# A change to a kernel

A Trainium2 kernel in Tile for eight cores. Each change is traced through the code before it is run; then its result is given, and at the end why.

## The reference

~~~python
import numpy as np
import jax
import jax.numpy as jnp
def _softmax(x, axis=-1):
    return jax.nn.softmax(x, axis=axis)
def _gelu(x):
    return jax.nn.gelu(x, approximate=True)
def _silu(x):
    return jax.nn.silu(x)
def _sigmoid(x):
    return jax.nn.sigmoid(x)
def _layernorm(x, axis=-1, eps=1e-05):
    m = jnp.mean(x, axis=axis, keepdims=True)
    v = jnp.var(x, axis=axis, keepdims=True)
    return (x - m) / jnp.sqrt(v + eps)
def _scatter_add(tgt, idx, src, axis=0):
    return tgt.at[idx].add(src)
def _segment_sum(src, seg, n):
    return jax.ops.segment_sum(src, seg, n)
kernel_name = 'mk_seq_preln_d1_jaxref_r4_37a244'
def setup_float32(seed: int=0):
    np.random.seed(seed)
    _w = jnp.asarray
    def _L0_attn_setup():
        import jax, jax.numpy as jnp
        import numpy as np
        EPS = 1e-06
        def _feature_map(x):
            return jax.nn.elu(x) + 1.0
        key = jax.random.key(0)
        ks = jax.random.split(key, 4)
        B, L, C = (4, 2048, 256)
        s = 1.0 / np.sqrt(C)
        x = jax.random.normal(ks[0], (B, L, C), dtype=jnp.float32)
        Wq = jax.random.normal(ks[1], (C, C), dtype=jnp.float32) * s
        Wk = jax.random.normal(ks[2], (C, C), dtype=jnp.float32) * s
        Wv = jax.random.normal(ks[3], (C, C), dtype=jnp.float32) * s
        bq = jnp.zeros((C,), jnp.float32)
        bk = jnp.zeros((C,), jnp.float32)
        bv = jnp.zeros((C,), jnp.float32)
        return {'x': x, 'Wq': Wq, 'bq': bq, 'Wk': Wk, 'bk': bk, 'Wv': Wv, 'bv': bv}
    _L0_attn_in = _L0_attn_setup()
    def _L0_ffn_setup():
        import jax, jax.numpy as jnp
        import numpy as np
        D_MODEL = 256
        NUM_EXPERTS = 8
        HIDDEN = 1024
        TOP_K = 2
        key = jax.random.key(0)
        ks = jax.random.split(key, 6)
        x = jax.random.normal(ks[0], (2, 256, D_MODEL), dtype=jnp.float32)
        gate_w = jax.random.normal(ks[1], (NUM_EXPERTS, D_MODEL), dtype=jnp.float32) * (1.0 / np.sqrt(D_MODEL))
        w1 = jax.random.normal(ks[2], (NUM_EXPERTS, HIDDEN, D_MODEL), dtype=jnp.float32) * (1.0 / np.sqrt(D_MODEL))
        b1 = jax.random.normal(ks[3], (NUM_EXPERTS, HIDDEN), dtype=jnp.float32) * 0.01
        w2 = jax.random.normal(ks[4], (NUM_EXPERTS, D_MODEL, HIDDEN), dtype=jnp.float32) * (1.0 / np.sqrt(HIDDEN))
        b2 = jax.random.normal(ks[5], (NUM_EXPERTS, D_MODEL), dtype=jnp.float32) * 0.01
        return {'x': x, 'gate_w': gate_w, 'w1': w1, 'b1': b1, 'w2': w2, 'b2': b2}
    _L0_ffn_in = _L0_ffn_setup()
    _d = {'L0_attn_x': _L0_attn_in['x'], 'L0_attn_Wq': _L0_attn_in['Wq'], 'L0_attn_bq': _L0_attn_in['bq'], 'L0_attn_Wk': _L0_attn_in['Wk'], 'L0_attn_bk': _L0_attn_in['bk'], 'L0_attn_Wv': _L0_attn_in['Wv'], 'L0_attn_bv': _L0_attn_in['bv'], 'L0_ffn_gate_w': _L0_ffn_in['gate_w'], 'L0_ffn_w1': _L0_ffn_in['w1'], 'L0_ffn_b1': _L0_ffn_in['b1'], 'L0_ffn_w2': _L0_ffn_in['w2'], 'L0_ffn_b2': _L0_ffn_in['b2']}
    _x0 = _d['L0_attn_x']
    _d['L0_attn_x'] = jax.random.normal(jax.random.fold_in(jax.random.key(0), 1), (1, 4096, 256), dtype=_x0.dtype)
    del _x0
    return _d
def reference_float32(L0_attn_x, L0_attn_Wq, L0_attn_bq, L0_attn_Wk, L0_attn_bk, L0_attn_Wv, L0_attn_bv, L0_ffn_gate_w, L0_ffn_w1, L0_ffn_b1, L0_ffn_w2, L0_ffn_b2):
    def _L0_attn_ref(x, Wq, bq, Wk, bk, Wv, bv):
        import jax, jax.numpy as jnp
        import numpy as np
        EPS = 1e-06
        def _feature_map(x):
            return jax.nn.elu(x) + 1.0
        B, L, C = x.shape
        H = 8
        D = C // H
        q = x @ Wq + bq
        k = x @ Wk + bk
        v = x @ Wv + bv
        q = q.reshape(B, L, H, D)
        k = k.reshape(B, L, H, D)
        v = v.reshape(B, L, H, D)
        Q = _feature_map(q)
        K = _feature_map(k)
        v_len = jnp.asarray(L, v.dtype)
        v_scaled = v / v_len
        KV = jnp.einsum('nshd,nshv->nhdv', K, v_scaled)
        Z = 1.0 / (jnp.einsum('nlhd,nhd->nlh', Q, K.sum(axis=1)) + EPS)
        out = jnp.einsum('nlhd,nhdv,nlh->nlhv', Q, KV, Z) * v_len
        return out.reshape(B, L, C)
    def _L0_ffn_ref(x, gate_w, w1, b1, w2, b2):
        import jax, jax.numpy as jnp
        import numpy as np
        D_MODEL = 256
        NUM_EXPERTS = 8
        HIDDEN = 1024
        TOP_K = 2
        B, S, D = x.shape
        xf = x.reshape(-1, D)
        T = xf.shape[0]
        gate_logits = xf @ gate_w.T
        gate_probs = jax.nn.softmax(gate_logits, axis=-1)
        topk_scores, topk_idx = jax.lax.top_k(gate_probs, TOP_K)
        topk_scores = topk_scores / jnp.sum(topk_scores, axis=-1, keepdims=True)
        combine = jnp.zeros((T, NUM_EXPERTS), dtype=x.dtype)
        combine = combine.at[jnp.arange(T)[:, None], topk_idx].set(topk_scores)
        h = jax.nn.relu(jnp.einsum('td,ehd->teh', xf, w1) + b1)
        expert_out = jnp.einsum('teh,edh->ted', h, w2) + b2
        out = jnp.einsum('ted,te->td', expert_out, combine)
        return out.reshape(B, S, D)
    x = L0_attn_x
    x = x + _L0_attn_ref(_layernorm(x, axis=-1), L0_attn_Wq, L0_attn_bq, L0_attn_Wk, L0_attn_bk, L0_attn_Wv, L0_attn_bv)
    x = x + _L0_ffn_ref(_layernorm(x, axis=-1), L0_ffn_gate_w, L0_ffn_w1, L0_ffn_b1, L0_ffn_w2, L0_ffn_b2)
    return x
_drawn_inputs = setup_float32
def setup_float32(seed=0):
    import zlib
    import numpy as np
    out = dict(_drawn_inputs(seed))
    spreads = {'L0_attn_bq': (0.0, 0.8), 'L0_attn_bk': (0.0, 0.8), 'L0_attn_bv': (0.0, 0.1)}
    factors = {'L0_attn_Wq': 2.801, 'L0_ffn_b1': 8.0, 'L0_ffn_b2': 8.0}
    for name, (base, spread) in spreads.items():
        noise = np.random.default_rng([zlib.crc32(name.encode()), seed]).standard_normal(out[name].shape)
        drawn = base * np.exp(spread * noise) if base else spread * noise
        out[name] = jnp.asarray(drawn.astype(out[name].dtype))
    for name, factor in factors.items():
        out[name] = (out[name] * factor).astype(out[name].dtype)
    return out
def setup_inputs():
    return {k: jnp.asarray(v).astype(jnp.bfloat16) for k, v in setup_float32(0).items()}
def reference(**inputs):
    out = reference_float32(**{k: v.astype(jnp.float32) for k, v in inputs.items()})
    return jax.tree.map(lambda v: v.astype(jnp.bfloat16), out)
~~~

## The kernel

This version passes the check below.

~~~python
import ml_dtypes
import numpy as np
from concourse import mybir
import concourse.bass as bass
from concourse.libnrt import PhysicalAddress, get_dma_mask_from_physical, logical_to_physical_core_id
BF = mybir.dt.bfloat16
F16 = mybir.dt.float16
F32 = mybir.dt.float32
I32 = mybir.dt.int32
U32 = mybir.dt.uint32
ACT = mybir.ActivationFunctionType
ALU = mybir.AluOpType
ET = mybir.EngineType
AX = mybir.AxisListType
G8 = [list(range(8))]
NE = 8
def input_shard_spec():
    c = ("core_a", "core_b", "hbm")
    return {
        "L0_attn_x": (None, c, None),
        "L0_ffn_w1": (c, None, None),
        "L0_ffn_w2": (c, None, None),
    }
def kernel(tc, ins, outs):
    nc = tc.nc
    x = ins["L0_attn_x"]
    out = outs[0]
    with (
        tc.sbuf_pool(name="cst", bufs=1) as cp,
        tc.sbuf_pool(name="ovl", bufs=1) as op,
        tc.psum_pool(name="gen", bufs=6) as gp,
        tc.psum_pool(name="acc", bufs=1) as qp,
    ):
        def bank(dt=F32):
            t = gp.tile([128, 512 if dt == F32 else 1024], dt, name="bank", tag="bank")
            return t
        top = [0]
        def early(name, shape, dt):
            n = 4 if dt == F32 else 2
            for d in shape[1:]:
                n *= d
            t = op.tile(shape, dt, name=name, offset=top[0])
            top[0] += (n + 31) // 32 * 32
            assert top[0] <= 32768
            return t
        RB = 65536
        RC = RB + 16384
        manual = tc.manual_schedule()
        manual.__enter__()
        xs = early("xs", [128, 4, 256], BF)
        ones = cp.tile([128, 128], BF, name="ones")
        nc.vector.memset(ones[:], 1.0)
        wkv = early("wkv", [128, 2, 512], BF)
        w1s = op.tile([128, 8, 256], BF, name="w1s", offset=RB)
        wq = early("wq", [128, 2, 256], BF)
        rows = cp.tile([96, 128], BF, name="rows")
        w2s = op.tile([128, 2, 1024], BF, name="w2s", offset=RB + 4096)
        bkv = cp.tile([128, 512], BF, name="bkv")
        bqr = cp.tile([128, 256], BF, name="bqr")
        two = cp.tile([128, 128], BF, name="two")
        ones = cp.tile([128, 128], BF, name="ones")
        nc.vector.memset(ones[:], 1.0)
        nc.vector.memset(bkv[:], 0.0)
        nc.vector.memset(bkv[0:2, 0:256], 1.0)
        nc.vector.memset(bqr[:], 0.0)
        nc.vector.memset(bqr[0:2, :], 1.0)
        nc.vector.memset(two[:], 0.0)
        nc.vector.memset(two[0:2, :], 1.0)
        xv = x[0].rearrange("(p i) d -> p i d", p=128)
        w1v = ins["L0_ffn_w1"][0].rearrange("(n p) d -> p n d", p=128)
        nc.sync.dma_start(out=xs[:, 0:2, :], in_=xv[:, 0:2, :])
        nc.scalar.dma_start(out=xs[:, 2:4, :], in_=xv[:, 2:4, :])
        nc.scalar.preload_act_table_set("natural_log_exp_and_others")
        nc.scalar.dma_start(out=bkv[0:1, 0:256], in_=ins["L0_attn_bk"][:].unsqueeze(0))
        nc.scalar.dma_start(out=bkv[0:1, 256:512], in_=ins["L0_attn_bv"][:].unsqueeze(0))
        nc.scalar.dma_start(out=bqr[0:1, :], in_=ins["L0_attn_bq"][:].unsqueeze(0))
        nc.sync.dma_start(out=wkv[:, :, 0:256], in_=ins["L0_attn_Wk"].rearrange("(k p) c -> p k c", p=128))
        nc.sync.dma_start(out=wkv[:, :, 256:512], in_=ins["L0_attn_Wv"].rearrange("(k p) c -> p k c", p=128))
        nc.sync.dma_start(out=w1s[:, 0:2, :], in_=w1v[:, 0:2, :])
        nc.sync.dma_start(out=wq[:], in_=ins["L0_attn_Wq"].rearrange("(k p) c -> p k c", p=128))
        nc.sync.dma_start(out=w2s[:], in_=ins["L0_ffn_w2"][0].rearrange("(m p) h -> p m h", p=128))
        nc.sync.dma_start(out=w1s[:, 2:8, :], in_=w1v[:, 2:8, :])
        nc.sync.dma_start(out=rows[80:96, :], in_=ins["L0_ffn_gate_w"].rearrange("e (j p) -> (e j) p", p=128))
        nc.sync.dma_start(out=rows[0:64, :], in_=ins["L0_ffn_b1"].rearrange("e (j p) -> (e j) p", p=128))
        nc.sync.dma_start(out=rows[64:80, :], in_=ins["L0_ffn_b2"].rearrange("e (j p) -> (e j) p", p=128))
        one = ones[:]
        eps = cp.tile([128, 1], F32, name="eps")
        nc.vector.memset(eps[:], 1e-5)
        neg1 = cp.tile([128, 1], F32, name="neg1")
        nc.vector.memset(neg1[:], -1.0)
        dif = cp.tile([128, 128], F32, name="dif")
        nc.gpsimd.iota(dif[:], [[1, 128]], base=0, channel_multiplier=-1, allow_small_or_imprecise_dtypes=True)
        ident = cp.tile([128, 128], BF, name="ident")
        nc.vector.tensor_scalar(out=ident[:], in0=dif[:], scalar1=0.0, scalar2=None, op0=ALU.is_equal)
        upper = cp.tile([128, 128], BF, name="upper")
        nc.vector.tensor_scalar(out=upper[:], in0=dif[:], scalar1=0.0, scalar2=None, op0=ALU.is_gt)
        vaug = early("vaug", [128, 4, 8, 33], BF)
        nc.vector.memset(vaug[:, :, :, 32:33], 1.0)
        epr = cp.tile([128, 8, 33], BF, name="epr")
        hi = float(np.asarray(1e-6 / 128, dtype=ml_dtypes.bfloat16))
        nc.gpsimd.memset(epr[:], 0.0)
        nc.gpsimd.memset(epr[0:64, :, 32:33], hi)
        nc.gpsimd.memset(epr[64:128, :, 32:33], (1e-6 - 64 * hi) / 64)
        hdif = cp.tile([128, 4], F32, name="hdif")
        nc.gpsimd.iota(hdif[:], [[-32, 4]], base=0, channel_multiplier=1, allow_small_or_imprecise_dtypes=True)
        hge = cp.tile([128, 4], F32, name="hge")
        nc.vector.tensor_scalar(out=hge[:], in0=hdif[:], scalar1=0.0, scalar2=None, op0=ALU.is_ge)
        hmask = cp.tile([128, 4], F32, name="hmask")
        nc.vector.scalar_tensor_tensor(out=hmask[:], in0=hdif[:], scalar=32.0, in1=hge[:], op0=ALU.is_lt, op1=ALU.mult)
        iota8 = cp.tile([128, 8], F32, name="iota8")
        nc.gpsimd.iota(iota8[:], [[1, 8]], base=0, channel_multiplier=0, allow_small_or_imprecise_dtypes=True)
        iota1 = cp.tile([128, 512], F16, name="iota1")
        nc.gpsimd.iota(iota1[:], [[1, 512]], base=1, channel_multiplier=0, allow_small_or_imprecise_dtypes=True)
        sid = cp.tile([128, 8], F32, name="sid")
        nc.gpsimd.iota(sid[:], [[128, 8]], base=0, channel_multiplier=1, allow_small_or_imprecise_dtypes=True)
        pm = [op.tile([128, 4, 512], BF, name=f"pm{e}", offset=32768 + 4096 * e) for e in range(NE)]
        def clear(*es):
            for e in es:
                nc.gpsimd.memset(pm[e][:].rearrange("p i c -> p (i c)").bitcast(F32), 0.0)
        clear(0, 1)
        pmx = cp.tile([128, 4, 1536], BF, name="pmx")
        cum = cp.tile([128, 9], F32, name="cum")
        nc.gpsimd.memset(cum[:, 0:1], 0.0)
        zer = cp.tile([128, 8], F32, name="zer")
        wte = cp.tile([128, 4, 10], BF, name="wte")
        nc.gpsimd.iota(wte[:, :, 8], [[0, 4]], base=1, channel_multiplier=1, allow_small_or_imprecise_dtypes=True)
        nc.gpsimd.iota(wte[:, :, 9], [[128, 4]], base=0, channel_multiplier=0, allow_small_or_imprecise_dtypes=True)
        nc.gpsimd.memset(zer[:], 0.0)
        ypsum = [qp.tile([128, 512], F32, name=f"ypsum{m}") for m in range(2)]
        wide = ones[:].unsqueeze(1).to_broadcast([128, 4, 128])
        for u in range(7):
            nc.tensor.matmul(ypsum[u % 2][:].rearrange("p (a c) -> p a c", a=4), lhsT=one, rhs=wide, start=True, stop=True)
        def rstd(out, tmp, var):
            nc.scalar.activation(out=tmp, in_=var, func=ACT.Ln, bias=eps[:])
            nc.scalar.activation(out=out, in_=tmp, func=ACT.Exp, scale=-0.5)
        st = cp.tile([128, 4, 6], F32, name="st")
        mv = cp.tile([128, 4, 2], F32, name="mv")
        lnv = cp.tile([128, 4], F32, name="lnv")
        rs = cp.tile([128, 4], F32, name="rs")
        xn = early("xn", [128, 4, 256], BF)
        xnt = early("xnt", [128, 2, 512], BF)
        tbs = [bank(BF) for _ in range(2)]
        kps = [bank() for _ in range(2)]
        vps = [bank() for _ in range(2)]
        for b in range(2):
            for i in (2 * b, 2 * b + 1):
                nc.vector.bn_stats(out=st[:, i, :], in_=xs[:, i, :])
            for i in (2 * b, 2 * b + 1):
                nc.vector.bn_aggr(out=mv[:, i, :], in_=st[:, i, :])
        w1o = [op.tile([128, 512], BF, name=f"w1o{q}", offset=RB + 8192 + 1024 * q) for q in range(4)]
        w2o = op.tile([128, 2048], BF, name="w2o", offset=RB + 12288)
        rstd(rs[:, 0:2], lnv[:, 0:2], mv[:, 0:2, 1])
        def bias(ts, b, c):
            nc.tensor.matmul(ts[b][:].rearrange("p (i c) -> p i c", i=2), lhsT=two[:], rhs=bkv[:, c:c + 256].unsqueeze(1).to_broadcast([128, 2, 256]), start=True, stop=False, skip_group_check=True)
        def project(ts, b, c):
            for u in range(2):
                for k in range(2):
                    nc.tensor.matmul(ts[b][:, u * 256:(u + 1) * 256], lhsT=xnt[:, k, b * 256 + u * 128:b * 256 + (u + 1) * 128], rhs=wkv[:, k, c:c + 256], start=False, stop=(k == 1), skip_group_check=True)
        def turn_xn(b):
            for u in range(2):
                for k in range(2):
                    nc.tensor.transpose(tbs[b][:, k * 256 + u * 128:k * 256 + u * 128 + 128], xn[:, 2 * b + u, k * 128:(k + 1) * 128], ident[:])
        bias(kps, 0, 0)
        bias(kps, 1, 0)
        rstd(rs[:, 2:4], lnv[:, 2:4], mv[:, 2:4, 1])
        ex = [early(f"ex{b}", [128, 512], BF) for b in range(2)]
        kf = early("kf", [128, 4, 256], BF)
        for i in range(4):
            nc.vector.tensor_scalar(out=xn[:, i, :], in0=xs[:, i, :], scalar1=mv[:, i, 0:1], scalar2=rs[:, i:i + 1], op0=ALU.subtract, op1=ALU.mult)
        turn_xn(0)
        bias(vps, 0, 256)
        turn_xn(1)
        bias(vps, 1, 256)
        for b in range(2):
            src = tbs[b][:, 0:512].rearrange("p (k t) -> p k t", k=2)
            dst = xnt[:, :, b * 256:(b + 1) * 256]
            if b == 0:
                nc.scalar.activation(out=dst, in_=src, func=ACT.Copy)
            else:
                nc.vector.tensor_copy(out=dst, in_=src)
        for k in range(2):
            for j in range(2):
                nc.tensor.matmul(ypsum[0][:, k * 256 + j * 128:k * 256 + (j + 1) * 128], lhsT=w1s[:, j, k * 128:(k + 1) * 128], rhs=ident[:], start=True, stop=True)
        nc.vector.tensor_copy(out=w1o[0][:], in_=ypsum[0][:])
        kvg = early("kvg", [128, 8, 66], F32)
        w1g = [cp.tile([128, 8, 512], BF, name=f"w1g{q}") for q in range(4)]
        w2g = [cp.tile([128, 8, 1024], BF, name=f"w2g{b}") for b in range(2)]
        coll = tc.collective(replica_groups=G8, shared_outs=[kvg[:], *[w[:] for w in w1g + w2g]], sems=7)
        cc = coll.__enter__()
        incs = {}
        def send(n, dst, src):
            incs[n] = (cc.sems[n], cc.remote_dma_broadcast_einops(dst, src, remote_sem=cc.sems[n], repeat="R p f -> S p R f"), dst)
        def recv(n):
            sem, inc, dst = incs[n]
            cc.wait_inc(sem, inc, acquire=[dst])
        send(1, w1g[0][:], w1o[0][:])
        clear(2, 3, 4, 5)
        for ts, c in ((kps, 0), (vps, 256)):
            for b in range(2):
                project(ts, b, c)
        for b in range(2):
            nc.scalar.activation(out=ex[b][:], in_=kps[b][:], func=ACT.Exp, bias=neg1[:])
            nc.vector.scalar_tensor_tensor(out=kf[:, 2 * b:2 * b + 2, :].rearrange("p i c -> p (i c)"), in0=ex[b][:], scalar=1.0, in1=kps[b][:], op0=ALU.min, op1=ALU.max)
        for b in range(2):
            nc.scalar.activation(out=vaug[:, 2 * b:2 * b + 2, :, 0:32], in_=vps[b][:].rearrange("p (i h c) -> p i h c", i=2, h=8), func=ACT.Copy)
        qf = [early(f"qf{h}", [128, 512], BF) for h in range(2)]
        exq = [early(f"exq{hh}", [128, 512], BF) for hh in range(2)]
        qps = []
        def query(hh):
            ps = bank()
            qps.append(ps)
            nc.tensor.matmul(ps[:].rearrange("p (a c) -> p a c", a=4), lhsT=bqr[:, hh * 128:(hh + 1) * 128], rhs=wide, start=True, stop=False)
            for k in range(2):
                nc.tensor.matmul(ps[:], lhsT=wq[:, k, hh * 128:(hh + 1) * 128], rhs=xnt[:, k, :], start=False, stop=(k == 1))
            nc.scalar.activation(out=exq[hh][:], in_=ps[:], func=ACT.Exp, bias=neg1[:])
        query(0)
        kvp = ypsum[1]
        for i in range(4):
            for hh in range(2):
                nc.tensor.matmul(kvp[:, hh * 256:hh * 256 + 132], lhsT=kf[:, i, hh * 128:(hh + 1) * 128], rhs=vaug[:, i, 4 * hh:4 * hh + 4, :].rearrange("p h c -> p (h c)"), start=(i == 0 and hh == 0), stop=(i == 3), skip_group_check=True)
        query(1)
        kvc = cp.tile([128, 2, 33], F32, name="kvc")
        kvv = kvp[:].rearrange("p (h c) -> p h c", h=2)
        for b in range(4):
            nc.vector.tensor_copy(out=kvc[32 * b:32 * b + 32, :, :], in_=kvv[32 * b:32 * b + 32, :, 33 * b:33 * b + 33])
        send(0, kvg[:], kvc[:].rearrange("p h c -> p (h c)"))
        def turn_w1(q, copy):
            ps = bank(BF)
            for k in range(2):
                for j in range(2):
                    nc.tensor.transpose(ps[:, k * 256 + j * 128:k * 256 + (j + 1) * 128], w1s[:, 2 * q + j, k * 128:(k + 1) * 128], ident[:])
            copy(w1o[q][:], ps[:, 0:512])
            send(1 + q, w1g[q][:], w1o[q][:])
        def act_copy(out, in_):
            nc.scalar.activation(out=out, in_=in_, func=ACT.Copy)
        def dve_copy(out, in_):
            nc.vector.tensor_copy(out=out, in_=in_)
        nc.vector.scalar_tensor_tensor(out=qf[0][:], in0=exq[0][:], scalar=1.0, in1=qps[0][:], op0=ALU.min, op1=ALU.max)
        turn_w1(1, dve_copy)
        turn_w1(2, act_copy)
        nc.vector.scalar_tensor_tensor(out=qf[1][:], in0=exq[1][:], scalar=1.0, in1=qps[1][:], op0=ALU.min, op1=ALU.max)
        turn_w1(3, act_copy)
        ps = bank(BF)
        nc.tensor.transpose(ps[:, 0:96], rows[:], ident[0:96, 0:96])
        smf = cp.tile([128, 96], F32, name="smf")
        gt = cp.tile([128, 2, 8], BF, name="gt")
        nc.vector.tensor_copy(out=gt[:], in_=ps[:, 80:96].rearrange("p (e k) -> p k e", k=2))
        nc.vector.tensor_copy(out=smf[:], in_=ps[:, 0:96])
        def turn_w2(q, n):
            ps = bank(BF)
            for j in range(n):
                for m in range(2):
                    c = j * 256 + m * 128
                    nc.tensor.transpose(ps[:, c:c + 128], w2s[:, m, (2 * q + j) * 128:(2 * q + j + 1) * 128], ident[:])
            return ps[:, 0:256 * n]
        tb = bank(BF)
        for i in range(4):
            for k in range(2):
                nc.tensor.transpose(tb[:, k * 512 + i * 128:k * 512 + i * 128 + 128], xs[:, i, k * 128:(k + 1) * 128], ident[:])
        xt = early("xt", [128, 2, 512], BF)
        act_copy(xt[:].rearrange("p k t -> p (k t)"), tb[:])
        act_copy(w2o[:, 0:1024], turn_w2(0, 4))
        send(5, w2g[0][:], w2o[:, 0:1024])
        sgp = bank()
        for k in range(2):
            nc.tensor.matmul(sgp[:, 0:8], lhsT=one, rhs=gt[:, k, :], start=(k == 0), stop=(k == 1))
        aps = [bank() for _ in range(4)]
        for ps in aps:
            nc.tensor.matmul(ps[:, 0:264], lhsT=one, rhs=epr[:].rearrange("p h c -> p (h c)"), start=True, stop=False, skip_group_check=True)
        recv(0)
        gps = ypsum
        kvs = cp.tile([128, 66], F32, name="kvs")
        nc.vector.tensor_reduce(out=kvs[:], in_=kvg[:].rearrange("p r c -> p c r"), axis=AX.X, op=ALU.add)
        bd = cp.tile([128, 2, 4, 33], BF, name="bd")
        nc.vector.tensor_tensor(
            out=bd[:],
            in0=kvs[:].rearrange("p (h c) -> p h c", h=2).unsqueeze(2).to_broadcast([128, 2, 4, 33]),
            in1=hmask[:].unsqueeze(1).unsqueeze(3).to_broadcast([128, 2, 4, 33]),
            op=ALU.mult,
        )
        gc = cp.tile([128, 2, 8], F32, name="gc")
        gs = cp.tile([128, 2, 2, 8], BF, name="gs")
        for k in range(2):
            nc.vector.scalar_tensor_tensor(out=gc[:, k, :], in0=sgp[:, 0:8], scalar=-1.0 / 256.0, in1=gt[:, k, :], op0=ALU.mult, op1=ALU.add)
        nc.vector.tensor_copy(out=gs[:, 0, :, :], in_=gc[:])
        nc.vector.tensor_tensor(out=gs[:, 1, :, :], in0=gc[:], in1=gs[:, 0, :, :], op=ALU.subtract)
        attn = early("attn", [128, 4, 256], BF)
        x1 = cp.tile([128, 4, 256], F32, name="x1")
        rden = cp.tile([128, 4, 8], F32, name="rden")
        at = early("at", [128, 2, 512], BF)
        st2 = cp.tile([128, 4, 6], F32, name="st2")
        mv2 = cp.tile([128, 4, 2], F32, name="mv2")
        mx = cp.tile([128, 4, 8], F32, name="mx")
        ix = cp.tile([128, 4, 8], U32, name="ix")
        def attend(i):
            for hh in range(2):
                nc.tensor.matmul(aps[i][:, hh * 132:(hh + 1) * 132], lhsT=qf[hh][:, i * 128:(i + 1) * 128], rhs=bd[:, hh, :, :].rearrange("p b c -> p (b c)"), start=False, stop=True, skip_group_check=True)
        def invert(i):
            den = aps[i][:, 0:264].rearrange("p (h c) -> p h c", c=33)[:, :, 32]
            if i < 2:
                nc.vector.reciprocal(out=rden[:, i, :], in_=den)
            else:
                nc.scalar.activation(out=rden[:, i, :], in_=den, func=ACT.Ln)
        def normal(i):
            pv = aps[i][:, 0:264].rearrange("p (h c) -> p h c", c=33)
            nc.vector.tensor_tensor(out=attn[:, i, :].rearrange("p (h c) -> p h c", c=32), in0=pv[:, :, 0:32], in1=rden[:, i, :].unsqueeze(2).to_broadcast([128, 8, 32]), op=ALU.mult)
            (nc.vector if i == 3 else nc.gpsimd).tensor_tensor(out=x1[:, i, :], in0=xs[:, i, :], in1=attn[:, i, :], op=ALU.add)
        def stats2(i):
            nc.vector.bn_stats(out=st2[:, i, :], in_=x1[:, i, :])
            nc.vector.bn_aggr(out=mv2[:, i, :], in_=st2[:, i, :])
        sq = cp.tile([128, 256], F32, name="sq")
        sums = cp.tile([128, 2, 2], F32, name="sums")
        m2 = cp.tile([128, 2], F32, name="m2")
        def sums2(i):
            nc.scalar.activation(out=sq[:], in_=x1[:, i, :], func=ACT.Copy, accum_out=sums[:, 0, i - 2:i - 1])
            nc.scalar.activation(out=sq[:], in_=x1[:, i, :], func=ACT.Square, accum_out=sums[:, 1, i - 2:i - 1])
        def gate(i):
            tb = bank(BF)
            for k in range(2):
                nc.tensor.transpose(tb[:, k * 128:k * 128 + 128], attn[:, i, k * 128:(k + 1) * 128], ident[:])
            nc.scalar.activation(out=at[:, :, i * 128:(i + 1) * 128], in_=tb[:, 0:256].rearrange("p (k t) -> p k t", k=2), func=ACT.Copy)
        def gate1(i):
            for k in range(2):
                for c in range(2):
                    nc.tensor.matmul(gps[i // 2][:, (i % 2) * 8:(i % 2) * 8 + 8], lhsT=at[:, k, i * 128:(i + 1) * 128], rhs=gs[:, c, k, :], start=False, stop=(k == 1 and c == 1), skip_group_check=True)
        def top2(b):
            for u in range(2):
                nc.vector.max(out=mx[:, 2 * b + u, :], in_=gps[b][:, u * 8:(u + 1) * 8])
            for u in range(2):
                nc.vector.max_index(out=ix[:, 2 * b + u, :], in_max=mx[:, 2 * b + u, :], in_values=gps[b][:, u * 8:(u + 1) * 8])
        for i in range(4):
            attend(i)
        def gate0():
            for i in range(4):
                for k in range(2):
                    for c in range(2):
                        nc.tensor.matmul(gps[i // 2][:, (i % 2) * 8:(i % 2 + 1) * 8], lhsT=xt[:, k, i * 128:(i + 1) * 128], rhs=gs[:, c, k, :], start=(i % 2 == 0 and k == 0 and c == 0), stop=False, skip_group_check=True)
        gate0()
        scratch = bank()
        def fill(n):
            for _ in range(n):
                nc.tensor.matmul(scratch[:].rearrange("p (a c) -> p a c", a=4), lhsT=one, rhs=wide, start=True, stop=True)
        fill(1)
        for i in range(4):
            invert(i)
        nc.scalar.activation(out=rden[:, 2:4, :], in_=rden[:, 2:4, :], func=ACT.Exp, scale=-1.0)
        for i in range(4):
            normal(i)
        clear(6, 7)
        gate(0)
        gate(1)
        gate1(0)
        gate(2)
        gate(3)
        gate1(1)
        fill(1)
        gate1(2)
        gate1(3)
        sums2(3)
        sums2(2)
        stats2(0)
        top2(0)
        top2(1)
        sel = cp.tile([128, 4, 2, 8], BF, name="sel")
        nc.vector.tensor_tensor(out=sel[:], in0=iota8[:].unsqueeze(1).unsqueeze(1).to_broadcast([128, 4, 2, 8]), in1=ix[:, :, 0:2].unsqueeze(3).to_broadcast([128, 4, 2, 8]), op=ALU.is_equal)
        ss = cp.tile([128, 4, 8], BF, name="ss")
        nc.vector.tensor_tensor(out=ss[:], in0=sel[:, :, 0, :], in1=sel[:, :, 1, :], op=ALU.add)
        fill(4)
        rk = bank()
        nc.tensor.matmul(rk[:, 0:32], lhsT=upper[:], rhs=ss[:].rearrange("p i e -> p (i e)"), start=True, stop=False, skip_group_check=True)
        for i in range(4):
            nc.tensor.matmul(rk[:, (i + 1) * 8:40].rearrange("p (i e) -> p i e", e=8), lhsT=one, rhs=ss[:, i:i + 1, :].to_broadcast([128, 4 - i, 8]), start=False, stop=(i == 3), skip_group_check=True)
        t2 = [turn_w2(2, 2), turn_w2(3, 2)]
        scratch = bank()
        fill(5)
        stats2(1)
        dl = cp.tile([128, 4], F32, name="dl")
        lnv2 = cp.tile([128, 4], F32, name="lnv2")
        rs2 = cp.tile([128, 4], F32, name="rs2")
        rsel = cp.tile([128, 4, 8], F32, name="rsel")
        nc.vector.scalar_tensor_tensor(out=m2[:], in0=sums[:, 0, :], scalar=1.0 / 65536.0, in1=sums[:, 0, :], op0=ALU.mult, op1=ALU.mult)
        nc.vector.scalar_tensor_tensor(out=mv2[:, 2:4, 1], in0=sums[:, 1, :], scalar=1.0 / 256.0, in1=m2[:], op0=ALU.mult, op1=ALU.subtract)
        nc.vector.scalar_tensor_tensor(out=rsel[:], in0=rk[:, 0:32].rearrange("p (i e) -> p i e", e=8), scalar=1.0, in1=ss[:], op0=ALU.add, op1=ALU.mult)
        nc.vector.tensor_scalar(out=mv2[:, 2:4, 0], in0=sums[:, 0, :], scalar1=1.0 / 256.0, scalar2=None, op0=ALU.mult)
        nc.vector.tensor_tensor_scan(out=cum[:, 1:9], data0=rk[:, 32:40], data1=zer[:], initial=0.0, op0=ALU.add, op1=ALU.add)
        cnt = cp.tile([128, 16], I32, name="cnt")
        nc.vector.tensor_scalar(out=cnt[:, 0:8], in0=rk[:, 32:40], scalar1=1.0, scalar2=None, op0=ALU.max)
        nc.vector.tensor_copy(out=cnt[:, 8:16], in_=cum[:, 0:8])
        rstd(rs2[:], lnv2[:], mv2[:, :, 1])
        xn2 = [cp.tile([128, 256], BF, name=f"xn2_{i}") for i in range(4)]
        nmr = cp.tile([128, 4], F32, name="nmr")
        dls = cp.tile([128, 4], F32, name="dls")
        e21 = cp.tile([128, 4], F32, name="e21")
        def onehot0(i):
            w = 128 * (i + 1)
            nc.vector.tensor_scalar(out=pm[0][:, i, 0:w], in0=iota1[:, 0:w], scalar1=rsel[:, i, 0:1], scalar2=None, op0=ALU.is_equal)
        onehot0(0)
        onehot0(1)
        nc.vector.scalar_tensor_tensor(out=nmr[:], in0=mv2[:, :, 0], scalar=-1.0, in1=rs2[:], op0=ALU.mult, op1=ALU.mult)
        for i in range(2):
            nc.scalar.activation(out=xn2[i][:], in_=x1[:, i, :], func=ACT.Identity, bias=nmr[:, i:i + 1], scale=rs2[:, i:i + 1])
        act_copy(w2o[:, 1024:1536], t2[0])
        onehot0(2)
        onehot0(3)
        for i in (2, 3):
            nc.vector.tensor_scalar(out=xn2[i][:], in0=x1[:, i, :], scalar1=mv2[:, i, 0:1], scalar2=rs2[:, i:i + 1], op0=ALU.subtract, op1=ALU.mult)
        engs = (ET.PE, ET.Activation, ET.DVE)
        eng = {ET.PE: nc.tensor, ET.Activation: nc.scalar, ET.DVE: nc.vector}
        why = "counts are sums of 512 zeros and ones"
        sr = {}
        _, ns = nc.values_load_multi_w_load_instructions(cnt[0:1, 0:8], engines=engs, min_val=1, max_val=512, skip_runtime_bounds_check_because=why)
        for en in engs:
            for g in range(2):
                for e in range(4 * g, 4 * g + 4):
                    sr[en, e] = eng[en].shape_register(e)
                eng[en].move_shape([sr[en, e] for e in range(4 * g, 4 * g + 4)], [[(1, ns[e])] for e in range(4 * g, 4 * g + 4)])
        _, offr = nc.values_load_multi_w_load_instructions(cnt[0:1, 8:16], engines=(ET.Activation, ET.DVE, ET.Pool), min_val=0, max_val=1024, skip_runtime_bounds_check_because=why)
        def pe(ap, e):
            return ap.shape_from_register(sr[ET.PE, e])
        def ac(ap, e):
            return ap.shape_from_register(sr[ET.Activation, e])
        def dv(ap, e):
            return ap.shape_from_register(sr[ET.DVE, e])
        for q in range(4):
            recv(1 + q)
        def onehot(e):
            for i in range(4 if e else 0):
                nc.vector.tensor_scalar(out=dv(pm[e][:, i, :], e), in0=dv(iota1[:], e), scalar1=rsel[:, i, e:e + 1], scalar2=None, op0=ALU.is_equal)
            nc.gpsimd.tensor_copy(out=pmx[:, :, bass.ds(offr[e], 512)], in_=pm[e][:])
        xg = cp.tile([128, 2, NE, 512], BF, name="xg")
        hs = [op.tile([128, 8, 512], BF, name=f"h{e}", offset=8192 * e if e < 6 else RC + 8192 * (e - 6)) for e in range(NE)]
        def gather(e):
            for m in range(2):
                ps = ypsum[m]
                for i in range(4):
                    nc.tensor.matmul(pe(ps[:], e), lhsT=xn2[i][:, m * 128:(m + 1) * 128], rhs=pe(pm[e][:, i, :], e), start=(i == 0), stop=(i == 3))
                nc.scalar.activation(out=ac(xg[:, m, e, :], e), in_=ac(ps[:], e), func=ACT.Copy)
        def layer1(e):
            h = hs[e]
            for j in range(8):
                if j == 4 and e == 0:
                    gather(1)
                ps = bank()
                for k in range(2):
                    c = k * 256 + (j % 2) * 128
                    nc.tensor.matmul(pe(ps[:], e), lhsT=w1g[j // 2][:, e, c:c + 128], rhs=pe(xg[:, k, e, :], e), start=(k == 0), stop=(k == 1))
                b = smf[:, e * 8 + j:e * 8 + j + 1]
                if j in ((0, 1, 3, 5, 7) if e < 6 else (0, 2, 4, 6)):
                    nc.scalar.activation(out=ac(h[:, j, :], e), in_=ac(ps[:], e), func=ACT.Relu, bias=b)
                else:
                    nc.vector.tensor_scalar(out=dv(h[:, j, :], e), in0=dv(ps[:], e), scalar1=b, scalar2=0.0, op0=ALU.add, op1=ALU.max)
        wt = cp.tile([128, 4, 2], F32, name="wt")
        dn = cp.tile([128, 4], F32, name="dn")
        wa = cp.tile([128, 2, 4, 8], F32, name="wa")
        ge = cp.tile([128, 2, 8, 8], F32, name="ge")
        own = cp.tile([128, 8, 8], F32, name="own")
        def weigh():
            nc.vector.tensor_tensor(out=dl[:], in0=mx[:, :, 1], in1=mx[:, :, 0], op=ALU.subtract)
            nc.vector.tensor_tensor(out=dls[:], in0=dl[:], in1=rs2[:], op=ALU.mult)
            nc.scalar.activation(out=e21[:], in_=dls[:], func=ACT.Exp)
            for c in range(2):
                nc.vector.tensor_tensor(out=ge[:, c, :, :], in0=sid[:].unsqueeze(2).to_broadcast([128, 8, 8]), in1=cum[:, c:c + 8].unsqueeze(1).to_broadcast([128, 8, 8]), op=ALU.is_ge)
        def weigh2():
            nc.vector.tensor_scalar(out=dn[:], in0=e21[:], scalar1=1.0, scalar2=None, op0=ALU.add)
            nc.vector.reciprocal(out=wt[:, :, 0], in_=dn[:])
            nc.vector.tensor_tensor(out=wt[:, :, 1], in0=e21[:], in1=wt[:, :, 0], op=ALU.mult)
        def weigh3():
            for c in range(2):
                nc.vector.tensor_tensor(out=wa[:, c, :, :], in0=sel[:, :, c, :], in1=wt[:, :, c:c + 1].to_broadcast([128, 4, 8]), op=ALU.mult)
            nc.vector.tensor_tensor(out=wte[:, :, 0:8], in0=wa[:, 0, :, :], in1=wa[:, 1, :, :], op=ALU.add)
            nc.vector.tensor_tensor(out=own[:], in0=ge[:, 0, :, :], in1=ge[:, 1, :, :], op=ALU.subtract)
        onehot(0)
        gather(0)
        act_copy(w2o[:, 1536:2048], t2[1])
        send(6, w2g[1][:], w2o[:, 1024:2048])
        onehot(1)
        for e in range(NE):
            if e + 2 < NE:
                onehot(e + 2)
            layer1(e)
            if e in (1, 2, 3):
                (weigh, weigh2, weigh3)[e - 1]()
            if e + 2 < NE:
                gather(e + 2)
        recv(5)
        recv(6)
        coll.__exit__(None, None, None)
        ys = [op.tile([128, 1536], BF, name=f"ys{m}", offset=RB + 8192 + 3072 * m) for m in range(2)]
        pwt = op.tile([128, 8, 512], BF, name="pwt", offset=RB)
        wsl = cp.tile([128, 8], F32, name="wsl")
        tid = cp.tile([128, 8], F32, name="tid")
        wsm = cp.tile([128, 8, 8], F32, name="wsm")
        yb = [ypsum, [bank(), bank()]]
        nc.scalar.activation(out=yb[1][0][:].rearrange("p (a c) -> p a c", a=4), in_=wide, func=ACT.Copy)
        nc.vector.memset(yb[1][1][:], 0.0)
        every = [op.tile([128, 7, 256], BF, name=f"every{b}", offset=8192 * (b + 1)) for b in range(4)]
        order = [1, 2, 3, 4, 5, 6, 7, 0]
        for n, e in enumerate(order):
            for m in range(2):
                for j in range(8):
                    c = (j % 4) * 256 + m * 128
                    nc.tensor.matmul(pe(yb[n % 2][m][:], e), lhsT=w2g[j // 4][:, e, c:c + 128], rhs=pe(hs[e][:, j, :], e), start=(j == 0), stop=(j == 7))
                b = smf[:, 64 + e * 2 + m:65 + e * 2 + m]
                dst = ys[m][:, bass.ds(offr[e], 512)] if e else dv(ys[m][:, 0:512], 0)
                src = yb[n % 2][m][:] if e else dv(yb[n % 2][m][:], 0)
                if m == (1 if n == 6 else 0) and n < 7 or n in (3, 5):
                    nc.scalar.activation(out=dst, in_=src, func=ACT.Identity, bias=b)
                else:
                    nc.vector.tensor_scalar(out=dst, in0=src, scalar1=b, scalar2=None, op0=ALU.add)
            if n == 2:
                ps = bank()
                for s in range(8):
                    for i in range(4):
                        nc.tensor.matmul(ps[:, s * 10:s * 10 + 10], lhsT=pmx[:, i, s * 128:(s + 1) * 128], rhs=wte[:, i, :], start=(s == 0 and i == 0), stop=(i == 3), skip_group_check=True)
                pw = ps[:, 0:80].rearrange("p (s e) -> p s e", e=10)
                nc.vector.tensor_reduce(out=tid[:], in_=pw[:, :, 8:10], axis=AX.X, op=ALU.add)
                nc.vector.tensor_tensor(out=wsm[:], in0=pw[:, :, 0:8], in1=own[:], op=ALU.mult)
                nc.vector.tensor_reduce(out=wsl[:], in_=wsm[:], axis=AX.X, op=ALU.add)
            for q in {3: range(6), 5: (6, 7)}.get(n, ()):
                nc.vector.tensor_scalar(out=pwt[:, q, :], in0=iota1[:], scalar1=tid[:, q:q + 1], scalar2=wsl[:, q:q + 1], op0=ALU.is_equal, op1=ALU.mult)
        yn = op.tile([128, 2, 8, 128], BF, name="yn", offset=40960)
        for m in range(2):
            for g in range(2):
                ps = bank(BF)
                for u in range(4):
                    nc.tensor.transpose(ps[:, u * 128:(u + 1) * 128], ys[m][:, (4 * g + u) * 128:(4 * g + u + 1) * 128], ident[:])
                (dve_copy if m else act_copy)(yn[:, m, 4 * g:4 * g + 4, :], ps[:, 0:512].rearrange("p (s t) -> p s t", s=4))
        res = [cp.tile([128, 256], BF, name=f"res{i}") for i in range(4)]
        ob = ypsum + [bank() for _ in range(2)]
        for i in range(4):
            for s in range(8):
                nc.tensor.matmul(ob[i][:, 0:256].rearrange("p (m d) -> p m d", m=2), lhsT=pwt[:, s, i * 128:(i + 1) * 128], rhs=yn[:, :, s, :], start=(s == 0), stop=(s == 7))
            nc.vector.tensor_tensor(out=res[i][:], in0=x1[:, i, :], in1=ob[i][:, 0:256], op=ALU.add)
        manual.__exit__(None, None, None)
        def home(arm):
            lg, node = arm.logical, arm.node_id_4
            to = logical_to_physical_core_id(lg - lg % 8, node, trn_type="TRN2")
            return lg % 8, PhysicalAddress.from_phys(to, node_id=node), to
        def mask(lg, node):
            a = logical_to_physical_core_id(lg, node, trn_type="TRN2")
            b = logical_to_physical_core_id(lg - lg % 8, node, trn_type="TRN2")
            return get_dma_mask_from_physical(a, b)
        with tc.collective(replica_groups=G8, shared_outs=[w[:] for w in every], sems=4) as cc:
            ov = out[0].rearrange("(r p i) d -> p r i d", r=8, p=128)
            for arm in tc.SwitchCoreId([ET.Pool, ET.SP], n=512):
                r, pa, to = home(arm)
                if r:
                    for i in range(4):
                        cc.remote_dma(every[i][:, r - 1, :], res[i][:], remote_sem=cc.sems[i], pid=pa.pnc, routing_id=pa.rid, dma_engine_mask=mask(arm.logical, arm.node_id_4))
                else:
                    cc.wait_entry_barrier(synchronizes=[w[:] for w in every])
                    total = sum(mask(arm.logical + q, arm.node_id_4).bit_count() for q in range(1, 8))
                    for i in range(4):
                        cc.wait_inc(cc.sems[i], total, acquire=[every[i][:]])
                    for i in range(5):
                        if i < 4:
                            nc.sync.dma_start(out=ov[:, 0, i, :], in_=res[i][:])
                        if i:
                            nc.sync.dma_start(out=ov[:, 1:8, i - 1, :], in_=every[i - 1][:])
~~~

## The check

Each version is built for the chip and then run in the instruction-level simulator with its race detector on. The run must end, and the outputs must be finite and agree with the reference within bounds. A version can fail by a data race, a semaphore race, a deadlock, NaN or inf, wrong values, a read of memory that it has not written, or a refusal by the build. The simulator fills memory that was never written with NaN and refuses most reads of bytes that still belong to an earlier tile. Tile gives a tile its slot at its first write; tiles of one tag take their slots in the order in which the code first writes them, while other ready work may be reordered; a deadlock over slots is found when the kernel is built.

## Change 1, to the kernel above

~~~diff
--- before.py
+++ after.py
@@ -48,8 +48,6 @@
         manual = tc.manual_schedule()
         manual.__enter__()
         xs = early("xs", [128, 4, 256], BF)
-        ones = cp.tile([128, 128], BF, name="ones")
-        nc.vector.memset(ones[:], 1.0)
         wkv = early("wkv", [128, 2, 512], BF)
         w1s = op.tile([128, 8, 256], BF, name="w1s", offset=RB)
         wq = early("wq", [128, 2, 256], BF)
@@ -62,22 +60,22 @@
         nc.vector.memset(ones[:], 1.0)
         nc.vector.memset(bkv[:], 0.0)
         nc.vector.memset(bkv[0:2, 0:256], 1.0)
-        nc.vector.memset(bqr[:], 0.0)
-        nc.vector.memset(bqr[0:2, :], 1.0)
+        nc.gpsimd.memset(bqr[:], 0.0)
+        nc.gpsimd.memset(bqr[0:2, :], 1.0)
         nc.vector.memset(two[:], 0.0)
         nc.vector.memset(two[0:2, :], 1.0)
         xv = x[0].rearrange("(p i) d -> p i d", p=128)
         w1v = ins["L0_ffn_w1"][0].rearrange("(n p) d -> p n d", p=128)
-        nc.sync.dma_start(out=xs[:, 0:2, :], in_=xv[:, 0:2, :])
-        nc.scalar.dma_start(out=xs[:, 2:4, :], in_=xv[:, 2:4, :])
+        for i in range(4):
+            (nc.scalar if i == 3 else nc.sync).dma_start(out=xs[:, i, :], in_=xv[:, i, :])
         nc.scalar.preload_act_table_set("natural_log_exp_and_others")
-        nc.scalar.dma_start(out=bkv[0:1, 0:256], in_=ins["L0_attn_bk"][:].unsqueeze(0))
-        nc.scalar.dma_start(out=bkv[0:1, 256:512], in_=ins["L0_attn_bv"][:].unsqueeze(0))
-        nc.scalar.dma_start(out=bqr[0:1, :], in_=ins["L0_attn_bq"][:].unsqueeze(0))
         nc.sync.dma_start(out=wkv[:, :, 0:256], in_=ins["L0_attn_Wk"].rearrange("(k p) c -> p k c", p=128))
+        nc.sync.dma_start(out=w1s[:, 0:2, :], in_=w1v[:, 0:2, :])
         nc.sync.dma_start(out=wkv[:, :, 256:512], in_=ins["L0_attn_Wv"].rearrange("(k p) c -> p k c", p=128))
-        nc.sync.dma_start(out=w1s[:, 0:2, :], in_=w1v[:, 0:2, :])
+        nc.sync.dma_start(out=bkv[0:1, 0:256], in_=ins["L0_attn_bk"][:].unsqueeze(0))
+        nc.sync.dma_start(out=bkv[0:1, 256:512], in_=ins["L0_attn_bv"][:].unsqueeze(0))
         nc.sync.dma_start(out=wq[:], in_=ins["L0_attn_Wq"].rearrange("(k p) c -> p k c", p=128))
+        nc.sync.dma_start(out=bqr[0:1, :], in_=ins["L0_attn_bq"][:].unsqueeze(0))
         nc.sync.dma_start(out=w2s[:], in_=ins["L0_ffn_w2"][0].rearrange("(m p) h -> p m h", p=128))
         nc.sync.dma_start(out=w1s[:, 2:8, :], in_=w1v[:, 2:8, :])
         nc.sync.dma_start(out=rows[80:96, :], in_=ins["L0_ffn_gate_w"].rearrange("e (j p) -> (e j) p", p=128))
@@ -92,10 +90,7 @@
         nc.gpsimd.iota(dif[:], [[1, 128]], base=0, channel_multiplier=-1, allow_small_or_imprecise_dtypes=True)
         ident = cp.tile([128, 128], BF, name="ident")
         nc.vector.tensor_scalar(out=ident[:], in0=dif[:], scalar1=0.0, scalar2=None, op0=ALU.is_equal)
-        upper = cp.tile([128, 128], BF, name="upper")
-        nc.vector.tensor_scalar(out=upper[:], in0=dif[:], scalar1=0.0, scalar2=None, op0=ALU.is_gt)
         vaug = early("vaug", [128, 4, 8, 33], BF)
-        nc.vector.memset(vaug[:, :, :, 32:33], 1.0)
         epr = cp.tile([128, 8, 33], BF, name="epr")
         hi = float(np.asarray(1e-6 / 128, dtype=ml_dtypes.bfloat16))
         nc.gpsimd.memset(epr[:], 0.0)
@@ -103,10 +98,6 @@
         nc.gpsimd.memset(epr[64:128, :, 32:33], (1e-6 - 64 * hi) / 64)
         hdif = cp.tile([128, 4], F32, name="hdif")
         nc.gpsimd.iota(hdif[:], [[-32, 4]], base=0, channel_multiplier=1, allow_small_or_imprecise_dtypes=True)
-        hge = cp.tile([128, 4], F32, name="hge")
-        nc.vector.tensor_scalar(out=hge[:], in0=hdif[:], scalar1=0.0, scalar2=None, op0=ALU.is_ge)
-        hmask = cp.tile([128, 4], F32, name="hmask")
-        nc.vector.scalar_tensor_tensor(out=hmask[:], in0=hdif[:], scalar=32.0, in1=hge[:], op0=ALU.is_lt, op1=ALU.mult)
         iota8 = cp.tile([128, 8], F32, name="iota8")
         nc.gpsimd.iota(iota8[:], [[1, 8]], base=0, channel_multiplier=0, allow_small_or_imprecise_dtypes=True)
         iota1 = cp.tile([128, 512], F16, name="iota1")
@@ -117,7 +108,7 @@
         def clear(*es):
             for e in es:
                 nc.gpsimd.memset(pm[e][:].rearrange("p i c -> p (i c)").bitcast(F32), 0.0)
-        clear(0, 1)
+        clear(0)
         pmx = cp.tile([128, 4, 1536], BF, name="pmx")
         cum = cp.tile([128, 9], F32, name="cum")
         nc.gpsimd.memset(cum[:, 0:1], 0.0)
@@ -142,35 +133,44 @@
         tbs = [bank(BF) for _ in range(2)]
         kps = [bank() for _ in range(2)]
         vps = [bank() for _ in range(2)]
+        sqx = cp.tile([128, 256], F32, name="sqx")
+        sx = cp.tile([128, 2], F32, name="sx")
+        mx2 = cp.tile([128, 1], F32, name="mx2")
+        for c, f in enumerate((ACT.Copy, ACT.Square)):
+            nc.scalar.activation(out=sqx[:], in_=xs[:, 3, :], func=f, accum_out=sx[:, c:c + 1])
         for b in range(2):
-            for i in (2 * b, 2 * b + 1):
+            for i in ((0, 1), (2,))[b]:
                 nc.vector.bn_stats(out=st[:, i, :], in_=xs[:, i, :])
-            for i in (2 * b, 2 * b + 1):
+            for i in ((0, 1), (2,))[b]:
                 nc.vector.bn_aggr(out=mv[:, i, :], in_=st[:, i, :])
+        nc.vector.scalar_tensor_tensor(out=mx2[:], in0=sx[:, 0:1], scalar=1.0 / 65536.0, in1=sx[:, 0:1], op0=ALU.mult, op1=ALU.mult)
+        nc.vector.scalar_tensor_tensor(out=mv[:, 3, 1:2], in0=sx[:, 1:2], scalar=1.0 / 256.0, in1=mx2[:], op0=ALU.mult, op1=ALU.subtract)
+        nc.vector.tensor_scalar(out=mv[:, 3, 0:1], in0=sx[:, 0:1], scalar1=1.0 / 256.0, scalar2=None, op0=ALU.mult)
         w1o = [op.tile([128, 512], BF, name=f"w1o{q}", offset=RB + 8192 + 1024 * q) for q in range(4)]
         w2o = op.tile([128, 2048], BF, name="w2o", offset=RB + 12288)
         rstd(rs[:, 0:2], lnv[:, 0:2], mv[:, 0:2, 1])
         def bias(ts, b, c):
-            nc.tensor.matmul(ts[b][:].rearrange("p (i c) -> p i c", i=2), lhsT=two[:], rhs=bkv[:, c:c + 256].unsqueeze(1).to_broadcast([128, 2, 256]), start=True, stop=False, skip_group_check=True)
+            nc.tensor.matmul(ts[b][:].rearrange("p (i c) -> p i c", i=2), lhsT=two[:], rhs=bkv[:, c:c + 256].unsqueeze(1).to_broadcast([128, 2, 256]), start=False, stop=True, skip_group_check=True)
         def project(ts, b, c):
             for u in range(2):
                 for k in range(2):
-                    nc.tensor.matmul(ts[b][:, u * 256:(u + 1) * 256], lhsT=xnt[:, k, b * 256 + u * 128:b * 256 + (u + 1) * 128], rhs=wkv[:, k, c:c + 256], start=False, stop=(k == 1), skip_group_check=True)
+                    nc.tensor.matmul(ts[b][:, u * 256:(u + 1) * 256], lhsT=xnt[:, k, b * 256 + u * 128:b * 256 + (u + 1) * 128], rhs=wkv[:, k, c:c + 256], start=(u == 0 and k == 0), stop=False, skip_group_check=True)
+            bias(ts, b, c)
         def turn_xn(b):
             for u in range(2):
                 for k in range(2):
                     nc.tensor.transpose(tbs[b][:, k * 256 + u * 128:k * 256 + u * 128 + 128], xn[:, 2 * b + u, k * 128:(k + 1) * 128], ident[:])
-        bias(kps, 0, 0)
-        bias(kps, 1, 0)
         rstd(rs[:, 2:4], lnv[:, 2:4], mv[:, 2:4, 1])
         ex = [early(f"ex{b}", [128, 512], BF) for b in range(2)]
         kf = early("kf", [128, 4, 256], BF)
         for i in range(4):
             nc.vector.tensor_scalar(out=xn[:, i, :], in0=xs[:, i, :], scalar1=mv[:, i, 0:1], scalar2=rs[:, i:i + 1], op0=ALU.subtract, op1=ALU.mult)
+        for k in range(2):
+            for j in range(2):
+                nc.tensor.matmul(ypsum[0][:, k * 256 + j * 128:k * 256 + (j + 1) * 128], lhsT=w1s[:, j, k * 128:(k + 1) * 128], rhs=ident[:], start=True, stop=True)
         turn_xn(0)
-        bias(vps, 0, 256)
         turn_xn(1)
-        bias(vps, 1, 256)
+        nc.vector.tensor_copy(out=w1o[0][:], in_=ypsum[0][:])
         for b in range(2):
             src = tbs[b][:, 0:512].rearrange("p (k t) -> p k t", k=2)
             dst = xnt[:, :, b * 256:(b + 1) * 256]
@@ -178,10 +178,13 @@
                 nc.scalar.activation(out=dst, in_=src, func=ACT.Copy)
             else:
                 nc.vector.tensor_copy(out=dst, in_=src)
-        for k in range(2):
-            for j in range(2):
-                nc.tensor.matmul(ypsum[0][:, k * 256 + j * 128:k * 256 + (j + 1) * 128], lhsT=w1s[:, j, k * 128:(k + 1) * 128], rhs=ident[:], start=True, stop=True)
-        nc.vector.tensor_copy(out=w1o[0][:], in_=ypsum[0][:])
+        upper = cp.tile([128, 128], BF, name="upper")
+        nc.vector.tensor_scalar(out=upper[:], in0=dif[:], scalar1=0.0, scalar2=None, op0=ALU.is_gt)
+        nc.vector.memset(vaug[:, :, :, 32:33], 1.0)
+        hge = cp.tile([128, 4], F32, name="hge")
+        nc.vector.tensor_scalar(out=hge[:], in0=hdif[:], scalar1=0.0, scalar2=None, op0=ALU.is_ge)
+        hmask = cp.tile([128, 4], F32, name="hmask")
+        nc.vector.scalar_tensor_tensor(out=hmask[:], in0=hdif[:], scalar=32.0, in1=hge[:], op0=ALU.is_lt, op1=ALU.mult)
         kvg = early("kvg", [128, 8, 66], F32)
         w1g = [cp.tile([128, 8, 512], BF, name=f"w1g{q}") for q in range(4)]
         w2g = [cp.tile([128, 8, 1024], BF, name=f"w2g{b}") for b in range(2)]
@@ -194,7 +197,7 @@
             sem, inc, dst = incs[n]
             cc.wait_inc(sem, inc, acquire=[dst])
         send(1, w1g[0][:], w1o[0][:])
-        clear(2, 3, 4, 5)
+        clear(1, 2, 3, 4, 5)
         for ts, c in ((kps, 0), (vps, 256)):
             for b in range(2):
                 project(ts, b, c)
~~~

### Trace

1. The diff, in order.
 - The first `ones` tile and its memset go; the second `ones` stays.
 - The two memsets of `bqr` move from VectorE to GpSimd.
 - The load of `xs` becomes four DMAs, i=3 on scalar and the rest on sync. The `bkv` and `bqr` loads move from the scalar to the sync queue. `w1s[:, 0:2, :]` loads before Wv.
 - `upper`, the ones column of `vaug`, `hge` and `hmask` move to after the copies into `xnt`.
 - `clear(0, 1)` becomes `clear(0)`; pm[1] joins the later clear.
 - New tiles `sqx`, `sx`, `mx2`: row group 3's statistics come from ScalarE sums and three VectorE ops.
 - `bias` moves from the front of the kps/vps accumulation to its end, with changed flags.
 - The w1 transposes into ypsum[0] move before `turn_xn(0)`, and their copy into `w1o[0]` before the xnt copies.

2. `ones`. The readers are `one = ones[:]` and `wide`, both after the surviving `ones = cp.tile(...)` and `nc.vector.memset(ones[:], 1.0)`. The offsets from `early` do not depend on it. Closed.

3. `bqr`. Does row 0 keep the DMA's bias? In code order come memset 0.0 on all partitions, memset 1.0 on rows 0:2, then the sync DMA of row 0. The two memsets overlap on partitions 0 and 1, which belong to Q7 core 0 both times, so no second core is involved. The DMA is a tracked write to the same tile, so it waits for the memsets. GpSimd writing SBUF is legal. The final rows are bq, 1.0, then zeros, as before. Closed.

4. Sync queue. Could a waiting DMA at its front form a cycle? The bkv loads wait for VectorE memsets at the head of that stream, and the bqr load waits for GpSimd's first two instructions. Neither depends on a later DMA. `xs[:, i, :]` for i = 0, 1, 2, 3 covers the tile once. Closed.

5. Moved constants. `ident` stays in its old place before its first reader.
 - `upper` is first read by the `rk` matmul.
 - `hmask` is first read by `bd`, after `recv(0)`.
 - `vaug[..., 32:33]` is first read by the kvp matmuls, after the project loop.
 All are written earlier in code. ScalarE writes columns 0:32 of `vaug` and VectorE column 32, so the bytes are disjoint. Closed.

6. `clear(1, 2, 3, 4, 5)`. pm[1] is first used by `onehot(1)`, far later; `onehot0` touches only pm[0], still cleared early. `.bitcast(F32)` covers 4*512 bf16 as 1024 words. Closed.

7. New statistics. For c=0 Copy gives sx[:,0] = sum x; for c=1 Square gives sx[:,1] = sum x². Both are fp32 accumulator outputs, the same form as in `sums2`.
 - mx2 = (s0/65536)*s0 = mean², since 256² = 65536.
 - mv[:,3,1] = s1/256 - mean², and mv[:,3,0] = s0/256.
 The bn loops now run for i = 0, 1 and then 2. Is anything of row 3 left unwritten? `st[:, 3]` is unwritten and also unread, because bn_aggr stops at i=2. `rstd(rs[:, 2:4], ..., mv[:, 2:4, 1])` follows the write of mv[:,3,1], and the xn op for i=3 follows mv[:,3,0]. Could the variance be negative and put NaN through Ln? x is standard normal over 256 columns, variance near 1, mean² near 1/256, so there is no harmful cancellation. Every operand is [128,1] fp32 at partition 0 in SBUF. `sqx` is written twice by ScalarE and read nowhere. Closed.

8. Accumulation flags. The Trainium skill's PSUM page states that `first_mm` clears the bits of the whole 2 KiB bank in the written quadrants, and that a matmul without it overwrites where the bit is clear and adds where it is set. For kps[0], with M = 128 and all four quadrants:
 - u=0,k=0, start=True: clears the bank, writes columns 0:256 and sets their bits.
 - u=0,k=1: adds on 0:256.
 - u=1,k=0, start=False: bits of 256:512 are clear, so it overwrites.
 - u=1,k=1: adds.
 - bias, start=False: all 512 bits are set, so it adds everywhere.
 Only one start is issued per bank, so no partial sum is lost. The bias product is row 0 + row 1, k+bk+1 for K and v+bv for V, unchanged. The tail with `stop=True` lies inside `project`, before any reader (`ex`, `kf`, `vaug`). `bias` is called only there, so it is neither dropped nor doubled. Closed.

9. Slots of tag "bank", 6 of them. First writes ran kps0, kps1, tbs0, vps0, tbs1, vps1. They now run tbs0, tbs1, kps0, kps1, vps0, vps1: still six. Can query(0), the seventh, block on a later reader? Its possible predecessors are read by the xnt copies, the `ex`/`kf` ops and the vaug copies, all written before `query(0)`. Then:
 - query(1) and turn_w1(1..3) take the other slots of these six.
 - The `rows` transpose takes the last.
 - `tb` needs qps[0]'s slot, whose readers are exq[0] and qf[0], issued before.
 - turn_w2(0,4) needs one more freed slot: the copy that reads turn_w1(1)'s bank is written before it, and so is qps[1]'s qf[1] op, which precedes turn_w1(3).
 No reader stands behind a waiter. A reused bank carrying set bits from another tile is also harmless, since each new holder's first matmul has start=True or is a transpose, which overwrites. Closed.

10. ypsum[0]. The warm-up matmuls on it precede; the four w1 matmuls have start=True with K=128 and disjoint 128-column ranges. Each start clears bits but not data, and nothing accumulates there. The copy to `w1o[0]` comes before `send(1, ...)`. `w1o` is created above the copy. TensorE waits for w1s before `turn_xn`, which costs time but makes no cycle, as that DMA does not depend on TensorE. The next writer of ypsum[0] is `gate0` through `gps`, ordered after the copy. Closed.

11. SBUF. `sqx` adds 1024 B, `sx` and `mx2` 32 B each padded: 1088. Does it fit? The op pool ends at RC + 16384 = 98304. The cst pool in bytes:
 - ones to iota8: 4064; iota1, sid, pmx: 13344; cum, zer, wte: 192; st, mv, lnv, rs: 192. Running 17792.
 - New tiles 1088: 18880.
 - w1g and w2g 65536: 84416.
 - kvc, smf, gt, kvs, bd, gc, gs 1664: 86080.
 - x1 4096, then rden, st2, mv2, mx, ix 512: 90688.
 - sq, sums, m2 1088: 91776. sel, ss, dl, lnv2, rs2, rsel, cnt 480: 92256.
 - xn2 2048, nmr, dls, e21 96: 94400. xg 16384: 110784.
 - wt, dn, wa, ge, own 1088: 111872. wsl, tid, wsm 320: 112192. res 2048: 114240.
 Sum 98304 + 114240 = 212544. The Trainium skill's SBUF page gives about 208 KiB usable on trn2, 212992 B. By that figure the total fits with 448 B left. Any small reservation by the builder would come out of those 448 B and is not visible in the printed lines.

12. Semaphores. The sends, `recv` calls and `sems=7` are untouched, and send(1) stays before send(0) on every core. `kvg`, `w1g` and `w2g` are allocated at the same program points, so no remote address differs between cores. Closed.

13. Weighing. No ordering, flag or value fault was found. The riskiest new access is the trailing bias matmul, closed by `start=(u == 0 and k == 0)` with one start per bank, so all 512 columns carry set bits when bias adds. The remaining risk is the thin SBUF margin of step 11, which by the sum still fits. The forecast is a pass.

Verdict before the run: it passes the check (chance of passing: 85 in 100).

### Result

The version passed the check.

## Why change 1 passed

A near version gave wrong values:

~~~text
AssertionError: relative error 2.056917e-02 > 2e-2
assert 0.020569167106828205 < 0.02
~~~

From that version to this one (the hunks that bear on the fault; 2 others are left out):

~~~diff
--- before.py
+++ after.py
@@ -61,19 +61,20 @@
         nc.vector.memset(bkv[:], 0.0)
         nc.vector.memset(bkv[0:2, 0:256], 1.0)
+        nc.gpsimd.memset(bqr[:], 0.0)
+        nc.gpsimd.memset(bqr[0:2, :], 1.0)
         nc.vector.memset(two[:], 0.0)
         nc.vector.memset(two[0:2, :], 1.0)
         xv = x[0].rearrange("(p i) d -> p i d", p=128)
         w1v = ins["L0_ffn_w1"][0].rearrange("(n p) d -> p n d", p=128)
-        for i in (0, 2):
-            nc.sync.dma_start(out=xs[:, i, :], in_=xv[:, i, :])
-            nc.scalar.dma_start(out=xs[:, i + 1, :], in_=xv[:, i + 1, :])
+        for i in range(4):
+            (nc.scalar if i == 3 else nc.sync).dma_start(out=xs[:, i, :], in_=xv[:, i, :])
         nc.scalar.preload_act_table_set("natural_log_exp_and_others")
-        nc.scalar.dma_start(out=bkv[0:1, 0:256], in_=ins["L0_attn_bk"][:].unsqueeze(0))
-        nc.scalar.dma_start(out=bkv[0:1, 256:512], in_=ins["L0_attn_bv"][:].unsqueeze(0))
-        nc.scalar.dma_start(out=bqr[0:1, :], in_=ins["L0_attn_bq"][:].unsqueeze(0))
         nc.sync.dma_start(out=wkv[:, :, 0:256], in_=ins["L0_attn_Wk"].rearrange("(k p) c -> p k c", p=128))
         nc.sync.dma_start(out=w1s[:, 0:2, :], in_=w1v[:, 0:2, :])
         nc.sync.dma_start(out=wkv[:, :, 256:512], in_=ins["L0_attn_Wv"].rearrange("(k p) c -> p k c", p=128))
+        nc.sync.dma_start(out=bkv[0:1, 0:256], in_=ins["L0_attn_bk"][:].unsqueeze(0))
+        nc.sync.dma_start(out=bkv[0:1, 256:512], in_=ins["L0_attn_bv"][:].unsqueeze(0))
         nc.sync.dma_start(out=wq[:], in_=ins["L0_attn_Wq"].rearrange("(k p) c -> p k c", p=128))
+        nc.sync.dma_start(out=bqr[0:1, :], in_=ins["L0_attn_bq"][:].unsqueeze(0))
         nc.sync.dma_start(out=w2s[:], in_=ins["L0_ffn_w2"][0].rearrange("(m p) h -> p m h", p=128))
         nc.sync.dma_start(out=w1s[:, 2:8, :], in_=w1v[:, 2:8, :])
@@ -108,6 +109,4 @@
             for e in es:
                 nc.gpsimd.memset(pm[e][:].rearrange("p i c -> p (i c)").bitcast(F32), 0.0)
-        nc.gpsimd.memset(bqr[:], 0.0)
-        nc.gpsimd.memset(bqr[0:2, :], 1.0)
         clear(0)
         pmx = cp.tile([128, 4, 1536], BF, name="pmx")
~~~

The easiest place to break was `bqr`, whose row 0 has two writers: the GpSimd memsets and the load `nc.sync.dma_start(out=bqr[0:1, :], in_=ins["L0_attn_bq"][:].unsqueeze(0))`. The version writes 0.0 everywhere, 1.0 on rows 0:2, and only then loads bq, so the query bias matmul adds bq + 1. Tile orders overlapping writes of a tile as the code issues them, so the last writer in code order wins.

The near version's code had `nc.gpsimd.memset(bqr[:], 0.0)` and `nc.gpsimd.memset(bqr[0:2, :], 1.0)` next to `clear(0)`, below the bqr load on the scalar queue. The memsets therefore wiped the loaded row: rows 0 and 1 both held 1.0, and the matmul added 2 in place of bq + 1. bq is drawn as 0.8 times normal noise, so it is not zero. The result is ordered, finite and wrong, hence no race report and only "relative error 2.056917e-02 > 2e-2". The excess is small likely because q enters numerator and denominator of a normalised attention and x is added back.

The printed hunks do not touch the accumulation order of `kps` and `vps`, and the order of the first kernel, which passes, is sound too: a leading bias with `start=True` sets all 512 columns, and the later products add. No run separates the moved memsets from the other lines that differ.

On a chip. No chip run of this version is shown, and a pass in the simulator leaves that open.

The trace in hindsight. The forecast was right. Step 3 decided it: it put the two memsets before the sync DMA and found row 0 still bq. Step 13 named the trailing bias matmul as the riskiest access; its reasoning in step 8 holds, but the near run points at `bqr`. Step 7 is false in "Every operand is [128,1] fp32 at partition 0 in SBUF": the two activations read `xs[:, 3, :]`, bf16 [128, 256], and write `sqx`, fp32 [128, 256]; the words fit only the three VectorE operations. The space sum of step 11 recounts to 98304 + 114240 = 212544, 448 below 212992. The pass settles its doubt about a builder reservation, and in the simulator the bank and accumulation questions of steps 8 and 9.

To carry over. When initialising memsets move to another engine or place, check that they still stand in the code before the DMA that fills part of the same tile: Tile keeps the code order of overlapping writes of a tile, so a later memset silently erases the load without any race.
